# A change to a kernel

A Trainium2 kernel in Tile. Each change is traced through the code before it is run; then its result is given, and at the end why.

## The kernel

This version passes the check below. Parts that the changes do not touch are left out, as marked.

~~~python
import math
from contextlib import ExitStack
import numpy as np
import concourse.bass as bass
import concourse.tile as tile
from concourse import mybir
F32 = mybir.dt.float32
AF = mybir.ActivationFunctionType
ALU = mybir.AluOpType
AX = mybir.AxisListType
PSUM = bass.MemoryType.PSUM
B = 2
C = 512
CC = 4
HW = 1024
NP = 8
# ... lines 17 to 22 left out
    return np.concatenate([v, v], axis=0)
def _column(v):
    out = np.zeros((128, 1), np.float32)
    v = np.asarray(v).reshape(-1)
    if v.size == 1:
        out[:] = v
    else:
        out[: v.size, 0] = v
    return out
def _pack(parts):
    at, n = {}, 0
    for name, a in parts:
        at[name] = (n, a.shape[1])
        n += a.shape[1]
    return np.ascontiguousarray(np.concatenate([a for _, a in parts], axis=1)), at
# ... lines 38 to 43 left out
def constants():
    p = np.arange(128)
    px, py = (p % 32).astype(np.float32), (p // 32).astype(np.float32)
    neg_y = np.stack([-(py + 4.0 * c) for c in range(8)], axis=1).astype(np.float32)
    j = np.arange(64)
    gx, gy = (j % 8).astype(np.float32), (j // 8).astype(np.float32)
    gj = np.zeros((128, 64), np.float32)
    gj[0:16], gj[16:32] = gx, gy
    line = (2.0 * np.arange(32, dtype=np.float32) / np.float32(31) - 1.0).astype(np.float32)
# ... lines 53 to 58 stand in the diff
        ("minus", np.broadcast_to(np.array([0.0, -1.0], np.float32), (128, 2))),
        ("neg_xh", -px[:, None] - np.float32(0.5)),
        ("neg_yh", neg_y - np.float32(0.5)),
        ("gx", np.broadcast_to(gx, (128, 64))),
        ("gy", np.broadcast_to(gy, (128, 64))),
        ("gj", gj),
# ... lines 65 to 75 stand in the diff
    z = np.zeros
    parts = []
    for name in ("bn1_g", "bn1_b", "bn2_g", "bn2_b", "out_b", "mlp_b1", "mlp_b2"):
        parts.append((name, _per_partition(i["L0_conv_" + name])))
    parts.append(("odw", _twice(np.asarray(i["L0_conv_off_dw_w"]).reshape(64, 36))))
    parts.append(("odw_b", _twice(np.asarray(i["L0_conv_off_dw_b"]).reshape(64, 1))))
    for name in ("cpb_b1", "cpb_b3"):
        parts.append((name, _column(i["L0_conv_" + name])))
    for name in ("cpb_b2", "cpb_w3"):
        halves = np.asarray(i["L0_conv_" + name]).reshape(2, 64, 1)
        parts.append((name, np.concatenate([_twice(halves[0]), _twice(halves[1])], axis=1)))
    parts.append(("cpb_w1", np.asarray(i["L0_conv_cpb_w1"]).T))
    for name in ("dw_b", "pw_b", "dc_b", "ln_g", "ln_b", "a_dw_b", "a_pw_b"):
        parts.append((name, _per_partition(i["L1_conv_" + name])))
# ... lines 90 to 96 stand in the diff
        parts.append((name, _per_partition(i["L3_conv_" + name])))
    b_qkv = np.asarray(i["L3_conv_b_qkv"]).reshape(8, 3, 64)
    parts.append(("b_q", _per_partition(b_qkv[:, 0].reshape(-1))))
    parts.append(("b_k", _per_partition(b_qkv[:, 1].reshape(-1))))
    vec, vec_at = _pack(parts)
    cst, cst_at, taps = constants()
    off_pw = np.asarray(i["L0_conv_off_pw_w"])
# ... lines 104 to 110 left out
        for a in range(2):
            pw_all[64 * h : 64 * h + 64, 2 * h + a, :] = off_pw[a][:, None]
    vw = np.asarray(i["L0_conv_vw"])
    vw_stack = z((128, CC, 64), f)
# ... lines 115 to 121 stand in the diff
        "vec": vec,
        "cst": cst,
        "taps": taps,
        "qw": _pair_blocks(np.asarray(i["L0_conv_qw"])),
        "kw": _pair_blocks(np.asarray(i["L0_conv_kw"])),
# ... lines 127 to 147 left out
class Net:
    def __init__(self, ctx, tc, ins, vec_at, cst_at):
        self.tc, self.nc, self.ins = tc, tc.nc, ins
        self.vec_at, self.cst_at = vec_at, cst_at
        self.keep = ctx.enter_context(tc.tile_pool(name="keep", bufs=1))
        self.x = self.keep.tile([128, B, CC, HW], F32, name="x_all", tag="x_all")
        self.vec_t = self.load("vec", self.keep)
        self.cst_t = self.load("cst", self.keep)
    def load_x(self):
        for b in range(B):
            for cc in range(CC):
                queue = (self.nc.sync, self.nc.gpsimd)[cc % 2]
                rows = slice(128 * cc, 128 * cc + 128)
                queue.dma_start(out=self.x[:, b, cc, :], in_=self.ins["x"][b, rows, :])
    def load(self, name, pool):
        src = self.ins[name]
        t = pool.tile(list(src.shape), F32, name=name + "_t", tag=name)
        self.nc.sync.dma_start(out=t, in_=src)
        return t
# ... lines 167 to 171 left out
    def vec(self, name, i=0, rows=slice(None)):
        at = self.vec_at[name][0] + i
        return self.vec_t[rows, at : at + 1]
    def vecs(self, name):
        at, n = self.vec_at[name]
        return self.vec_t[:, at : at + n]
# ... lines 178 to 219 stand in the diff
    xnT = simT.rearrange("p (b q) (h c) -> p b (q h) c", b=B, c=C)
    with ExitStack() as ctx:
        w = net.pool(ctx, "qkv_w")
        ps = net.psum(ctx, "qkv_ps", 8)
        qw, kw, vw = (net.load(n, w) for n in ("qw", "kw", "vw"))
        pw_feat, pw_all = net.load("pw_feat", w), net.load("pw_all", w)
# ... lines 226 to 229 left out
        def bank(name):
            return ps.tile([128, 512], F32, name=name, tag="ps")
        with ExitStack() as part:
# ... lines 233 to 238 left out
            for p in range(NP):
                b, cc = divmod(p, CC)
                xn = tmp.tile([128, HW], F32, name="xn", tag="xn")
# ... lines 242 to 253 left out
                for q in range(2):
                    pt = bank("pt")
# ... lines 256 to 292 left out
                wts = tmp.tile([128, 8, 512], F32, name="wts", tag="wts", bufs=1)
                hx = tmp.tile([128, 512], F32, name="hx", tag="hx")
                t = tmp.tile([128, 512], F32, name="ht", tag="ht")
                hat(nc, hx, t, grid[0], net.cst("neg_xh"))
                for c in range(8):
                    t = tmp.tile([128, 512], F32, name="ht", tag="ht")
# ... lines 299 to 363 left out
            pos = tmp.tile([32, 64, 32], F32, name="pos", tag="pos")
# ... lines 365 to 377 left out
def biased_scores(net, q_pad, kbd, feat, w2, simT):
    nc = net.nc
    with ExitStack() as ctx:
        ctx.enter_context(net.tc.manual_schedule(engines={mybir.EngineType.PE}))
        small = net.pool(ctx, "cpb_w", 1)
        first = net.pool(ctx, "cpb_ab", 4)
# ... lines 384 to 386 left out
        ps_h = net.psum(ctx, "cpb_ps_h", 3)
# ... lines 388 to 403 left out
        parts = {}
# ... lines 405 to 439 left out
                ph = ps_h.tile([128, HW], F32, name="ph", tag="ph")
# ... lines 441 to 451 left out
            lo = lows.tile([128, HW], F32, name="lo", tag="lo")
            nc.scalar.activation(lo, phs[0], AF.Relu, bias=b2_lo)
            hi = highs.tile([128, HW], F32, name="hi", tag="hi")
# ... lines 455 to 457 left out
        def last_layer(sim, j, sums, n):
            for t in range(2):
                nc.tensor.matmul(
# ... lines 461 to 465 left out
                    skip_group_check=True,
                )
        def scores(p):
            sim = ps_sim.tile([128, HW], F32, name="sim", tag="sim")
            for n in range(2):
                for t in range(2):
                    nc.tensor.matmul(
# ... lines 473 to 477 left out
                        skip_group_check=True,
# ... lines 479 to 486 left out
        for p, j in groups:
# ... lines 488 to 492 left out
            for t in range(2):
                pair = [hidden(2 * p + t, j + k, t == 1 and k == 1) for k in range(2)]
                sums.append(second_layer(pair))
                if pending is not None:
                    last_layer(sim, pending[1], pending[2], t)
            if j == 0:
                if pending is not None:
                    store(pending[0], sim)
                sim = scores(p)
            pending = (p, j, sums)
# ... lines 503 to 653 stand in the diff
                    )
                else:
# ... lines 656 to 726 stand in the diff
            nc.vector.tensor_reduce(pooled[:, cc, 0:1], src, AX.X, ALU.max)
            nc.vector.tensor_reduce(pooled[:, cc, 1:2], src, AX.X, ALU.add)
            nc.vector.tensor_scalar(
                pooled[:, cc, 1:2], pooled[:, cc, 1:2], 1.0 / HW, None, ALU.mult
            )
            nc.vector.tensor_scalar(
# ... lines 733 to 735 left out
                net.vec("a_dw_b", cc),
                ALU.mult,
                ALU.add,
            )
        pg = bank("pg")
        for oc in range(CC):
# ... lines 742 to 748 stand in the diff
                )
        gs = tmp.tile([128, CC, 2], F32, name="gs", tag="gs")
        nc.vector.tensor_tensor(
            gs,
            pg[:, : 2 * CC].rearrange("p (c t) -> p c t", t=2),
# ... lines 754 to 780 stand in the diff
        nc.vector.tensor_copy(whole, inside)
        nc.vector.tensor_copy(first, whole)
        nc.vector.tensor_tensor(above, first, inside, ALU.is_gt)
# ... lines 784 to 790 stand in the diff
        nc.vector.tensor_tensor(away, at, first, ALU.subtract)
        near = []
        for k in range(2):
            t = new(f"near{k}")
            nc.scalar.activation(t, away, AF.Abs, bias=net.cst("minus")[:, k : k + 1])
            nc.scalar.activation(t, t, AF.Relu, bias=1.0, scale=-1.0)
            near.append(t)
        for k in range(4):
            dy, dx = divmod(k, 2)
# ... lines 800 to 899 stand in the diff
    nc.vector.tensor_scalar(pos, pos, 0.0, 10.0, ALU.max, ALU.mult)
    nc.vector.tensor_tensor(out, pos, tmp, ALU.add)
def layer2(net):
    nc, x = net.nc, net.x
    with ExitStack() as ctx:
        w = net.pool(ctx, "l2_w")
        tmp = net.pool(ctx, "l2_tmp", 2)
        ps = net.psum(ctx, "l2_ps", 6)
# ... lines 908 to 910 left out
        ones = w.tile([128, 128], F32, name="ones2", tag="ones2")
        nc.gpsimd.memset(ones, 1.0)
        def bank(name):
            return ps.tile([128, 512], F32, name=name, tag="ps")
# ... lines 915 to 976 left out
                norm = tmp.tile([128, 512], F32, name="norm", tag="norm")
# ... lines 978 to 989 left out
def layer3(net, out):
    nc, x = net.nc, net.x
    ident = net.cst("ident")
    scale = 64**-0.5
    with ExitStack() as ctx:
        w = net.pool(ctx, "l3_w")
        act = net.pool(ctx, "l3_act", 1)
        tmp = net.pool(ctx, "l3_tmp", 2)
        ps = net.psum(ctx, "l3_ps", 2)
        def banks(name):
            return ps.tile([128, HW], F32, name=name, tag="two")
# ... lines 1001 to 1011 left out
        mean = w.tile([128, B, CC], F32, name="mean", tag="mean")
# ... lines 1013 to 1040 left out
        add = w.tile([128, B, CC], F32, name="add", tag="add")
# ... lines 1042 to 1045 left out
        for b in range(B):
# ... lines 1047 to 1117 left out
            with net.tc.manual_schedule(engines={mybir.EngineType.PE}):
                ahead = probabilities(0, 0)
                for at_step, (hp, n, i) in enumerate(steps):
# ... lines 1121 to 1131 left out
                            pt = ps.tile([128, 512], F32, name="pt", tag="pt")
# ... lines 1133 to 1145 left out
                    po = ps.tile([128, 512], F32, name="po", tag="po")
                    for t in range(8):
                        for r, aT in zip((0, 64), aTs):
                            c0 = 128 * hp + r
                            nc.tensor.matmul(
# ... lines 1151 to 1155 left out
                                skip_group_check=True,
                            )
                    nc.vector.tensor_copy(o[:, hp, half(n)], po)
            for oc in range(CC):
# ... lines 1160 to 1169 left out
                y = tmp.tile([128, HW], F32, name="y", tag="y")
                nc.vector.scalar_tensor_tensor(
                    y, pf, net.vec("b_out", oc), x[:, b, oc, :], ALU.add, ALU.add
                )
                nc.sync.dma_start(out=out[b, 128 * oc : 128 * oc + 128, :], in_=y)
def program(tc, ins, out, vec_at, cst_at):
# ... lines 1176 to 1183 stand in the diff
    import concourse.bacc as _bacc
    from concourse.bass_utils import run_bass_kernel_spmd as _run
    arrays, vec_at, cst_at = layouts(inputs)
    nc = _bacc.Bacc("TRN2", target_bir_lowering=False, num_devices=1)
    ins = {
# ... lines 1189 to 1196 left out
~~~

## The check

Each version is built for the chip and then run in the instruction-level simulator with its race detector on. The run must end, and the outputs must be finite and agree with the reference within bounds. A version can fail by a data race, a semaphore race, a deadlock, NaN or inf, wrong values, a read of memory that it has not written, or a refusal by the build. The simulator fills memory that was never written with NaN and refuses most reads of bytes that still belong to an earlier tile. Tile gives a tile its slot at its first write; tiles of one tag take their slots in the order in which the code first writes them, while other ready work may be reordered; a deadlock over slots is found when the kernel is built.

## Change 1, to the kernel above

~~~diff
--- before.py
+++ after.py
@@ -53,6 +53,12 @@
     groups = np.zeros((128, 128), np.float32)
     for g in range(8):
         groups[16 * g : 16 * g + 16, 16 * g : 16 * g + 16] = 1.0 / 16
+    y, x = np.divmod(np.arange(HW), 32)
+    taps = np.zeros((HW, 9, 2), np.float32)
+    for k in range(9):
+        taps[:, k, 0] = y + k // 3 - 1
+        taps[:, k, 1] = x + k % 3 - 1
+    taps = taps.reshape(8, 128, 18).transpose(1, 0, 2).reshape(128, 144)
     parts = [
         ("ident", np.eye(128, dtype=np.float32)),
         ("groups", groups),
@@ -65,11 +71,6 @@
         ("line", np.broadcast_to(line, (128, 32))),
     ]
     packed, at = _pack(parts)
-    y, x = np.divmod(np.arange(HW), 32)
-    taps = np.zeros((18, HW), np.float32)
-    for k in range(9):
-        taps[2 * k] = y + k // 3 - 1
-        taps[2 * k + 1] = x + k % 3 - 1
     return packed, at, taps
 def layouts(i):
     f = np.float32
@@ -90,7 +91,10 @@
     dw = np.asarray(i["L1_conv_dw_w"]).reshape(2, 128, 9)
     parts.append(("dw", np.concatenate([dw[0], dw[1]], axis=1)))
     parts.append(("a_dw", _per_partition(np.asarray(i["L1_conv_a_dw_w"])[:, 0, 1, 1])))
-    parts.append(("off_b", _column(i["L1_conv_off_b"])))
+    off_b = np.zeros((128, 1), np.float32)
+    for r in (0, 32):
+        off_b[r : r + 18, 0] = np.asarray(i["L1_conv_off_b"])
+    parts.append(("off_b", off_b))
     parts.append(("bq", _column(i["L2_conv_bq"])))
     parts.append(("gamma", _column(i["L2_conv_gamma"])))
     for name in ("gn_scale", "gn_bias", "b_out"):
@@ -115,7 +119,7 @@
     for g in range(8):
         vw_stack[64 * (g % 2) : 64 * (g % 2) + 64, g // 2] = vw[g].T
     off_w = np.asarray(i["L1_conv_off_w"]).reshape(18, CC, 128, 9).transpose(2, 1, 3, 0)
-    dc_w = np.asarray(i["L1_conv_dc_w"]).reshape(C, CC, 128, 9).transpose(2, 1, 3, 0)
+    dc_w = np.asarray(i["L1_conv_dc_w"]).reshape(C, CC, 128, 9).transpose(2, 3, 1, 0)
     qkv = np.asarray(i["L3_conv_W_qkv"]).reshape(C, 8, 3, 64)
     arrays = {
         "x": np.asarray(i["x"]).reshape(B, C, HW),
@@ -178,42 +182,67 @@
     def cst(self, name, rows=slice(None)):
         at, n = self.cst_at[name]
         return self.cst_t[rows, at : at + n]
-    def pool(self, ctx, name, bufs=1):
-        return ctx.enter_context(self.tc.tile_pool(name=name, bufs=bufs))
-    def psum(self, ctx, name, bufs=1):
-        return ctx.enter_context(self.tc.tile_pool(name=name, bufs=bufs, space=PSUM))
+    def pool(self, ctx, name, bufs=1, **kw):
+        return ctx.enter_context(self.tc.tile_pool(name=name, bufs=bufs, **kw))
+    def psum(self, ctx, name, bufs=1, **kw):
+        return ctx.enter_context(self.tc.tile_pool(name=name, bufs=bufs, space=PSUM, **kw))
 def half(n):
     return slice(512 * n, 512 * n + 512)
+def weave(main, aside, first=0, every=1):
+    for i, _ in enumerate(main):
+        if i >= first and (i - first) % every == 0:
+            next(aside, None)
+    for _ in aside:
+        pass
 def hat(nc, out, tmp, src, neg_at):
     nc.scalar.activation(tmp, src, AF.Abs, bias=neg_at)
     nc.scalar.activation(out, tmp, AF.Relu, bias=1.0, scale=-1.0)
-def layer0(net):
-    nc, x = net.nc, net.x
+def layers0and1(net):
+    nc = net.nc
     bn = 1.0 / math.sqrt(1.0 + 1e-5)
-    with ExitStack() as l0:
-        sim_pool = net.pool(l0, "l0_sim")
+    s2 = net.keep.tile([128, CC], F32, name="s2", tag="s2")
+    nc.vector.tensor_scalar(s2, net.vecs("bn2_g"), bn, None, ALU.mult)
+    with ExitStack() as later:
+        scores = ExitStack()
+        sim_pool = net.pool(scores, "l0_sim", side="right")
         simT = sim_pool.tile([128, NP, HW], F32, name="simT", tag="simT")
         vbd = sim_pool.tile([128, NP, 128], F32, name="vbd", tag="vbd")
         out_w = net.load("out_w", sim_pool)
-        s2 = sim_pool.tile([128, CC], F32, name="s2", tag="s2")
-        nc.vector.tensor_scalar(s2, net.vecs("bn2_g"), bn, None, ALU.mult)
         with ExitStack() as l0a:
             big = net.pool(l0a, "l0_q")
             q_pad = big.tile([128, NP, 34, 34], F32, name="q_pad", tag="q_pad")
             kbd = big.tile([128, NP, 128], F32, name="kbd", tag="kbd")
-            dram = l0a.enter_context(
-                net.tc.tile_pool(name="cpb_dram", bufs=1, space=bass.MemoryType.DRAM)
-            )
+            dram = net.pool(l0a, "cpb_dram", space=bass.MemoryType.DRAM)
             feat = dram.tile([32, 2048], F32, name="feat_d", tag="feat_d")
             w2 = net.load("w2", big)
             queries_keys_values(net, bn, simT, q_pad, kbd, vbd, feat)
             biased_scores(net, q_pad, kbd, feat, w2, simT)
+        later.enter_context(net.tc.manual_schedule(engines={mybir.EngineType.PE}))
         with ExitStack() as l0b:
-            wts = net.pool(l0b, "l0_mlp_w")
-            mlp_w1 = net.load("mlp_w1", wts)
-            mlp_w2 = net.load("mlp_w2", wts)
-            softmax_values(net, simT, vbd, out_w)
-            mlp(net, s2, mlp_w1, mlp_w2)
+            mlp = Mlp(net, l0b, s2)
+            soft = net.pool(scores, "att_tmp", 2, side="right")
+            with ExitStack() as ctx:
+                ps = net.psum(ctx, "att_ps", 4)
+                for _ in softmax_values(net, 0, simT, vbd, soft, ps):
+                    pass
+            mlp.open_psum(l0b)
+            with ExitStack() as ctx:
+                ps = net.psum(ctx, "att_ps1", 1)
+                project(net, 0, simT, out_w, mlp.bank)
+                weave(mlp.run(0), softmax_values(net, 1, simT, vbd, soft, ps), 1, 3)
+                project(net, 1, simT, out_w, mlp.bank)
+            scores.close()
+            features = Features(net, later)
+            with ExitStack() as ctx:
+                ps = net.psum(ctx, "ft_ps0", 2)
+                weave(mlp.run(1), features.run(0, ps), 4, 1)
+        with ExitStack() as l1:
+            deform = Deform(net, l1, features)
+            with ExitStack() as ctx:
+                ps = net.psum(ctx, "ft_ps1", 1)
+                weave(deform.run(0), features.run(1, ps), 10, 2)
+            for _ in deform.run(1):
+                pass
 def queries_keys_values(net, bn, simT, q_pad, kbd, vbd, feat):
     nc, x = net.nc, net.x
     ident = net.cst("ident")
@@ -503,151 +532,172 @@
         for n in range(2):
             last_layer(sim, pending[1], pending[2], n)
         store(NP - 1, sim)
-def softmax_values(net, simT, vbd, out_w):
+def softmax_values(net, b, simT, vbd, tmp, ps):
+    nc = net.nc
+    ident = net.cst("ident")
+    def banks(name):
+        return ps.tile([128, HW], F32, name=name, tag="two")
+    def attention(p):
+        pt = banks("pt").rearrange("p (h j) -> p h j", j=64)
+        for c in range(8):
+            nc.tensor.transpose(
+                pt[:, 2 * c : 2 * c + 2, :].rearrange("p h j -> p (h j)"),
+                simT[:, p, 128 * c : 128 * c + 128],
+                ident,
+            )
+        m = tmp.tile([128, 16], F32, name="m", tag="m")
+        nc.vector.tensor_reduce(m, pt, AX.X, ALU.max)
+        e = tmp.tile([128, 16, 64], F32, name="e", tag="e")
+        nc.vector.tensor_tensor(e, pt, m.unsqueeze(2).to_broadcast([128, 16, 64]), ALU.subtract)
+        nc.scalar.activation(e, e, AF.Exp)
+        s = tmp.tile([128, 16], F32, name="s", tag="s")
+        nc.vector.tensor_reduce(s, e, AX.X, ALU.add)
+        nc.vector.reciprocal(s, s)
+        nc.vector.tensor_tensor(e, e, s.unsqueeze(2).to_broadcast([128, 16, 64]), ALU.mult)
+        return e
+    def values(p, e):
+        pb = banks("pb")
+        for c in range(8):
+            nc.tensor.transpose(
+                pb[:, 128 * c : 128 * c + 128],
+                e[:, 2 * c : 2 * c + 2, :].rearrange("p h j -> p (h j)"),
+                ident,
+            )
+        at = tmp.tile([128, HW], F32, name="at", tag="at")
+        nc.scalar.copy(at, pb)
+        return at
+    def product(p, at):
+        po = banks("po")
+        for n in range(2):
+            nc.tensor.matmul(
+                po[:, half(n)], lhsT=vbd[:, p, :], rhs=at[:, half(n)], start=True, stop=True
+            )
+        nc.vector.tensor_copy(simT[:, p, :], po)
+    first = CC * b
+    ahead = attention(first)
+    yield
+    for p in range(first, first + CC):
+        now = ahead
+        if p + 1 < first + CC:
+            ahead = attention(p + 1)
+            yield
+        at = values(p, now)
+        yield
+        product(p, at)
+        yield
+def project(net, b, simT, out_w, bank):
     nc, x = net.nc, net.x
-    ident = net.cst("ident")
-    with ExitStack() as ctx:
-        tmp = net.pool(ctx, "att_tmp", 2)
-        ps_t = net.psum(ctx, "att_ps_t", 2)
-        ps_o = net.psum(ctx, "att_ps_o", 4)
-        for p in range(NP):
-            b, cc = divmod(p, CC)
-            pt = ps_t.tile([128, 16, 64], F32, name="pt", tag="pt")
-            for c in range(8):
-                nc.tensor.transpose(
-                    pt[:, 2 * c : 2 * c + 2, :].rearrange("p h j -> p (h j)"),
-                    simT[:, p, 128 * c : 128 * c + 128],
-                    ident,
-                )
-            m = tmp.tile([128, 16], F32, name="m", tag="m")
-            nc.vector.tensor_reduce(m, pt, AX.X, ALU.max)
-            e = tmp.tile([128, 16, 64], F32, name="e", tag="e")
-            nc.vector.tensor_tensor(e, pt, m.unsqueeze(2).to_broadcast([128, 16, 64]), ALU.subtract)
-            nc.scalar.activation(e, e, AF.Exp)
-            s = tmp.tile([128, 16], F32, name="s", tag="s")
-            nc.vector.tensor_reduce(s, e, AX.X, ALU.add)
-            nc.vector.reciprocal(s, s)
-            nc.vector.tensor_tensor(e, e, s.unsqueeze(2).to_broadcast([128, 16, 64]), ALU.mult)
-            pb = ps_t.tile([128, HW], F32, name="pb", tag="pt")
-            for c in range(8):
-                nc.tensor.transpose(
-                    pb[:, 128 * c : 128 * c + 128],
-                    e[:, 2 * c : 2 * c + 2, :].rearrange("p h j -> p (h j)"),
-                    ident,
-                )
-            at = tmp.tile([128, HW], F32, name="at", tag="at")
-            nc.scalar.copy(at, pb)
-            for n in range(2):
-                po = ps_o.tile([128, 512], F32, name="po", tag="po")
-                nc.tensor.matmul(po, lhsT=vbd[:, p, :], rhs=at[:, half(n)], start=True, stop=True)
-                nc.vector.tensor_copy(simT[:, p, half(n)], po)
-            if cc == CC - 1:
-                for oc in range(CC):
-                    for n in range(2):
-                        po = ps_o.tile([128, 512], F32, name="po", tag="po")
-                        for k in range(CC):
-                            nc.tensor.matmul(
-                                po,
-                                lhsT=out_w[:, k, 128 * oc : 128 * oc + 128],
-                                rhs=simT[:, CC * b + k, half(n)],
-                                start=(k == 0),
-                                stop=(k == CC - 1),
-                            )
-                        xt = x[:, b, oc, half(n)]
-                        nc.vector.scalar_tensor_tensor(
-                            xt, po, net.vec("out_b", oc), xt, ALU.add, ALU.add
-                        )
-def mlp(net, s2, mlp_w1, mlp_w2):
-    nc, x = net.nc, net.x
-    with ExitStack() as ctx:
-        xp = net.pool(ctx, "mlp_x", 2)
-        hp = net.pool(ctx, "mlp_h", 20)
-        ps_h = net.psum(ctx, "mlp_ps_h", 4)
-        ps_o = net.psum(ctx, "mlp_ps_o", 4)
-        for t in range(4):
-            b, n = divmod(t, 2)
-            xn = xp.tile([128, CC, 512], F32, name="xn2", tag="xn2")
+    for oc in range(CC):
+        for n in range(2):
+            po = bank("po")
+            for k in range(CC):
+                nc.tensor.matmul(
+                    po,
+                    lhsT=out_w[:, k, 128 * oc : 128 * oc + 128],
+                    rhs=simT[:, CC * b + k, half(n)],
+                    start=(k == 0),
+                    stop=(k == CC - 1),
+                )
+            xt = x[:, b, oc, half(n)]
+            nc.vector.scalar_tensor_tensor(xt, po, net.vec("out_b", oc), xt, ALU.add, ALU.add)
+class Mlp:
+    LAG = 2
+    def __init__(self, net, ctx, s2):
+        self.net, self.s2 = net, s2
+        w = net.pool(ctx, "mlp_w")
+        self.xp = net.pool(ctx, "mlp_x", 2)
+        self.hp = net.pool(ctx, "mlp_h", self.LAG + 3)
+        self.w1, self.w2 = net.load("mlp_w1", w), net.load("mlp_w2", w)
+    def open_psum(self, ctx):
+        self.acc = self.net.psum(ctx, "mlp_acc", 1)
+        self.ps = self.net.psum(ctx, "mlp_ps", 2)
+    def bank(self, name):
+        return self.ps.tile([128, 512], F32, name=name, tag="ps")
+    def run(self, b):
+        net, nc, x = self.net, self.net.nc, self.net.x
+        for n in range(2):
+            xn = self.xp.tile([128, CC, 512], F32, name="xn2", tag="xn2")
             for cc in range(CC):
                 nc.vector.tensor_scalar(
                     xn[:, cc, :],
                     x[:, b, cc, half(n)],
-                    s2[:, cc : cc + 1],
+                    self.s2[:, cc : cc + 1],
                     net.vec("bn2_b", cc),
                     ALU.mult,
                     ALU.add,
                 )
+            accs = [
+                self.acc.tile([128, 512], F32, name="acc", tag=f"acc{oc}") for oc in range(CC)
+            ]
             hs = []
+            def add(m):
+                for oc in range(CC):
+                    nc.tensor.matmul(
+                        accs[oc],
+                        lhsT=self.w2[:, m, 128 * oc : 128 * oc + 128],
+                        rhs=hs[m],
+                        start=(m == 0),
+                        stop=(m == 15),
+                    )
             for m in range(16):
-                ph = ps_h.tile([128, 512], F32, name="ph", tag="ph")
+                ph = self.bank("ph")
                 for k in range(CC):
                     nc.tensor.matmul(
                         ph,
-                        lhsT=mlp_w1[:, k, 128 * m : 128 * m + 128],
+                        lhsT=self.w1[:, k, 128 * m : 128 * m + 128],
                         rhs=xn[:, k, :],
                         start=(k == 0),
                         stop=(k == CC - 1),
                     )
-                h = hp.tile([128, 512], F32, name="h", tag="h")
+                h = self.hp.tile([128, 512], F32, name="h", tag="h")
                 nc.scalar.activation(h, ph, AF.Gelu, bias=net.vec("mlp_b1", m))
                 hs.append(h)
+                if m >= self.LAG:
+                    add(m - self.LAG)
+                yield
+            for m in range(16 - self.LAG, 16):
+                add(m)
             for oc in range(CC):
-                po = ps_o.tile([128, 512], F32, name="po", tag="po")
-                for m in range(16):
-                    nc.tensor.matmul(
-                        po,
-                        lhsT=mlp_w2[:, m, 128 * oc : 128 * oc + 128],
-                        rhs=hs[m],
-                        start=(m == 0),
-                        stop=(m == 15),
-                    )
                 xt = x[:, b, oc, half(n)]
                 nc.vector.scalar_tensor_tensor(
-                    xt, po, net.vec("mlp_b2", oc), xt, ALU.add, ALU.add
-                )
-def layer1(net):
-    nc = net.nc
-    with ExitStack() as ctx:
-        w = net.pool(ctx, "l1_w")
-        off_w = net.load("off_w", w)
-        taps = net.load("taps", w)
-        dc_w = w.tile([128, CC, 9, C], F32, name="dc_w_t", tag="dc_w")
-        for cc in range(CC):
-            nc.sync.dma_start(out=dc_w[:, cc, :, :], in_=net.ins["dc_w"][:, cc, :, :])
-        ones = w.tile([128, 128], F32, name="ones", tag="ones")
-        nc.gpsimd.memset(ones, 1.0 / C)
-        d_pad = w.tile([128, CC, 34, 34], F32, name="d_pad", tag="d_pad")
-        nc.gpsimd.memset(d_pad, 0.0)
-        gate = w.tile([128, B, CC], F32, name="gate", tag="gate")
-        pos = w.tile([18, 2, 512], F32, name="pos18", tag="pos18")
-        dram = ctx.enter_context(
-            net.tc.tile_pool(name="l1_dram", bufs=B, space=bass.MemoryType.DRAM)
+                    xt, accs[oc], net.vec("mlp_b2", oc), xt, ALU.add, ALU.add
+                )
+SHIFTS = (35, 36, 69, 70)
+FIRSTS = 34 * 30 + 31
+class Features:
+    def __init__(self, net, ctx):
+        self.net, nc = net, net.nc
+        w = net.pool(ctx, "ft_w", side="right")
+        self.tmp = net.pool(ctx, "ft_tmp", side="right")
+        self.small = net.pool(ctx, "ft_small", B, side="right")
+        self.ctx = ctx
+        self.dram = net.pool(ctx, "l1_dram", B, space=bass.MemoryType.DRAM)
+        self.pw_w, self.a_pw_w, self.off_w, self.taps = (
+            net.load(n, w) for n in ("pw_w", "a_pw_w", "off_w", "taps")
         )
-        for b in range(B):
-            corners = dram.tile([FIRSTS, 4 * C], F32, name="corners", tag="corners")
-            features(net, b, d_pad, corners, gate, off_w, taps, pos)
-            deform(net, b, d_pad, corners, gate, dc_w, ones, pos)
-SHIFTS = (0, 1, 32, 33)
-FIRSTS = HW - 33
-def features(net, b, d_pad, corners, gate, off_w, taps, pos):
-    nc, x = net.nc, net.x
-    ident = net.cst("ident")
-    with ExitStack() as ctx:
-        tmp = net.pool(ctx, "ft")
-        ps = net.psum(ctx, "ft_ps", 8)
-        pw_w, a_pw_w = net.load("pw_w", tmp), net.load("a_pw_w", tmp)
+        self.x_pad = w.tile([128, 34, 34], F32, name="x_pad", tag="x_pad")
+        nc.gpsimd.memset(self.x_pad, 0.0)
+        self.d_pad, self.corners, self.gate, self.idx, self.wts = {}, {}, {}, {}, {}
+    def run(self, b, ps):
+        net, nc, x, tmp = self.net, self.net.nc, self.net.x, self.tmp
+        ident = net.cst("ident")
         def bank(name):
             return ps.tile([128, 512], F32, name=name, tag="ps")
-        x_pad = tmp.tile([128, 2, 34, 34], F32, name="x_pad", tag="x_pad")
-        nc.gpsimd.memset(x_pad, 0.0)
+        pads = net.pool(self.ctx, f"ft_pad{b}", side="right")
+        d_pad = pads.tile([128, CC, 34, 34], F32, name="d_pad", tag="d_pad")
+        nc.gpsimd.memset(d_pad, 0.0)
+        self.d_pad[b] = d_pad
+        corners = self.dram.tile([FIRSTS, 4 * C], F32, name="corners", tag="corners")
+        self.corners[b] = corners
         dw = tmp.tile([128, 2, 32, 32], F32, name="dw", tag="dw")
         for cc in range(2):
             nc.scalar.copy(
-                x_pad[:, cc, 1:33, 1:33], x[:, b, cc, :].rearrange("p (y x) -> p y x", x=32)
+                self.x_pad[:, 1:33, 1:33], x[:, b, cc, :].rearrange("p (y x) -> p y x", x=32)
             )
             acc = dw[:, cc, :, :]
             for t in range(9):
                 ky, kx = divmod(t, 3)
-                view = x_pad[:, cc, ky : ky + 32, kx : kx + 32]
+                view = self.x_pad[:, ky : ky + 32, kx : kx + 32]
                 if t == 0:
                     nc.vector.tensor_scalar(
                         acc, view, net.vec("dw", 9 * cc), net.vec("dw_b", cc), ALU.mult, ALU.add
@@ -656,71 +706,83 @@
                     nc.vector.scalar_tensor_tensor(
                         acc, view, net.vec("dw", 9 * cc + t), acc, ALU.mult, ALU.add
                     )
+        yield
+        self.channel_gate(b, bank)
+        yield
         flat = dw.rearrange("p c y x -> p c (y x)")
-        dT = tmp.tile([128, 8, C], F32, name="dT", tag="dT")
         for oc in range(CC):
-            d = tmp.tile([128, HW], F32, name="d", tag="d", bufs=2)
             stats = tmp.tile([128, 2, nc.vector.BN_STATS_DIM], F32, name="stats", tag="stats", bufs=2)
             for n in range(2):
                 pd = bank("pd")
                 for k in range(2):
                     nc.tensor.matmul(
                         pd,
-                        lhsT=pw_w[:, k, 128 * oc : 128 * oc + 128],
+                        lhsT=self.pw_w[:, k, 128 * oc : 128 * oc + 128],
                         rhs=flat[:, k, half(n)],
                         start=(k == 0),
                         stop=(k == 1),
                     )
-                nc.scalar.activation(d[:, half(n)], pd, AF.Identity, bias=net.vec("pw_b", oc))
-                nc.vector.bn_stats(stats[:, n, :], d[:, half(n)])
+                d = d_pad[:, oc, 1 + 16 * n : 17 + 16 * n, 1:33]
+                nc.scalar.activation(
+                    d,
+                    pd.rearrange("p (y x) -> p y x", x=32),
+                    AF.Identity,
+                    bias=net.vec("pw_b", oc),
+                )
+                nc.vector.bn_stats(stats[:, n, :], d)
+                yield
             mv = tmp.tile([128, 2], F32, name="mv", tag="mv", bufs=2)
             nc.vector.bn_aggr(mv, stats)
             rstd = tmp.tile([128, 1], F32, name="rstd", tag="rstd", bufs=2)
             nc.vector.tensor_scalar(rstd, mv[:, 1:2], 1e-5, None, ALU.add)
             nc.scalar.activation(rstd, rstd, AF.Sqrt)
             nc.vector.reciprocal(rstd, rstd)
+            d = d_pad[:, oc, 1:33, 1:33]
             nc.vector.tensor_scalar(d, d, mv[:, 0:1], rstd, ALU.subtract, ALU.mult)
-            nc.gpsimd.tensor_copy(
-                d_pad[:, oc, 1:33, 1:33], d.rearrange("p (y x) -> p y x", x=32)
-            )
-            for g in range(2):
-                pt = bank("pt")
-                for c in range(4):
-                    at = 512 * g + 128 * c
-                    nc.tensor.transpose(pt[:, 128 * c : 128 * c + 128], d[:, at : at + 128], ident)
-                nc.scalar.copy(
-                    dT[:, 4 * g : 4 * g + 4, 128 * oc : 128 * oc + 128],
-                    pt.rearrange("p (c k) -> p c k", k=128),
-                )
+        yield
         rows = corners.rearrange("r (s c) -> r s c", c=C)
-        for s, shift in enumerate(SHIFTS):
-            last = FIRSTS - 896 + shift
-            nc.sync.dma_start(out=rows[: 128 - shift, s, :], in_=dT[shift:, 0, :])
-            nc.sync.dma_start(
-                out=rows[128 - shift : 896 - shift, s, :].rearrange("(t p) c -> p t c", p=128),
-                in_=dT[:, 1:7, :],
-            )
-            nc.sync.dma_start(out=rows[896 - shift :, s, :], in_=dT[:last, 7, :])
-        for n in range(2):
-            po = bank("po")
-            for t in range(9):
-                ky, kx = divmod(t, 3)
-                for cc in range(CC):
+        flat = d_pad.rearrange("p c y x -> p c (y x)")
+        for c in range(9):
+            pt = bank("pt")
+            for oc in range(CC):
+                nc.tensor.transpose(
+                    pt[:, 128 * oc : 128 * oc + 128], flat[:, oc, 128 * c : 128 * c + 128], ident
+                )
+            dT = tmp.tile([128, C], F32, name="dT", tag="dT", bufs=3)
+            nc.scalar.copy(dT, pt)
+            for s, shift in enumerate(SHIFTS):
+                lo, hi = max(0, shift - 128 * c), min(128, FIRSTS + shift - 128 * c)
+                at = 128 * c - shift
+                nc.sync.dma_start(out=rows[at + lo : at + hi, s, :], in_=dT[lo:hi, :])
+            if c % 2 == 1:
+                yield
+        po = bank("po")
+        for t in range(9):
+            ky, kx = divmod(t, 3)
+            for cc in range(CC):
+                for n in range(2):
                     nc.tensor.matmul(
-                        po[:18, :].rearrange("p (y x) -> p y x", x=32),
-                        lhsT=off_w[:, cc, t, :],
+                        po[32 * n : 32 * n + 18, :].rearrange("p (y x) -> p y x", x=32),
+                        lhsT=self.off_w[:, cc, t, :],
                         rhs=d_pad[:, cc, 16 * n + ky : 16 * n + ky + 16, kx : kx + 32],
                         start=(t == 0 and cc == 0),
                         stop=(t == 8 and cc == CC - 1),
-                    )
-            nc.vector.scalar_tensor_tensor(
-                pos[:, n, :],
-                po[:18, :],
-                net.vec("off_b", rows=slice(0, 18)),
-                taps[:, half(n)],
-                ALU.add,
-                ALU.add,
-            )
+                        skip_group_check=True,
+                    )
+            if t < 8:
+                yield
+        pos = tmp.tile([18, 2, 512], F32, name="pos18", tag="pos18")
+        for n in range(2):
+            rows = slice(32 * n, 32 * n + 18)
+            nc.vector.tensor_scalar(
+                pos[:, n, :], po[rows, :], net.vec("off_b", rows=rows), None, ALU.add
+            )
+        yield
+        self.samples(b, pos, bank)
+    def channel_gate(self, b, bank):
+        net, nc, x, tmp = self.net, self.net.nc, self.net.x, self.tmp
+        gate = self.small.tile([128, CC], F32, name="gate", tag="gate")
+        self.gate[b] = gate
         pooled = tmp.tile([128, 2, 2], F32, name="pooled", tag="pooled")
         for cc in range(2):
             src = x[:, b, 2 + cc, :]
@@ -742,7 +804,7 @@
             for k in range(2):
                 nc.tensor.matmul(
                     pg[:, 2 * oc : 2 * oc + 2],
-                    lhsT=a_pw_w[:, k, 128 * oc : 128 * oc + 128],
+                    lhsT=self.a_pw_w[:, k, 128 * oc : 128 * oc + 128],
                     rhs=pooled[:, k, :],
                     start=(k == 0),
                     stop=(k == 1),
@@ -754,27 +816,27 @@
             net.vecs("a_pw_b").unsqueeze(2).to_broadcast([128, CC, 2]),
             ALU.add,
         )
-        nc.vector.tensor_tensor(gate[:, b, :], gs[:, :, 0], gs[:, :, 1], ALU.add)
-        nc.scalar.activation(gate[:, b, :], gate[:, b, :], AF.Sigmoid)
-def sampling(net, pos, idx, wts):
-    nc = net.nc
-    ident = net.cst("ident")
-    with ExitStack() as ctx:
-        tmp = net.pool(ctx, "smp_tmp")
-        ps = net.psum(ctx, "smp_ps")
-        pp = ps.tile([128, 8, 9, 2], F32, name="pp", tag="pp")
+        nc.vector.tensor_tensor(gate, gs[:, :, 0], gs[:, :, 1], ALU.add)
+        nc.scalar.activation(gate, gate, AF.Sigmoid)
+    def samples(self, b, pos, bank):
+        net, nc, tmp = self.net, self.net.nc, self.tmp
+        ident = net.cst("ident")
+        idx = self.small.tile([128, 8, 9], mybir.dt.int32, name="idx", tag="idx")
+        wts = self.small.tile([128, 8, 9, 4], F32, name="wts", tag="wts")
+        self.idx[b], self.wts[b] = idx, wts
+        pp = bank("pp")
         for c in range(8):
             n, at = divmod(128 * c, 512)
             nc.tensor.transpose(
-                pp[:, c, :, :].rearrange("p k a -> p (k a)"),
-                pos[:, n, at : at + 128],
-                ident[:18, :18],
+                pp[:, 18 * c : 18 * c + 18], pos[:, n, at : at + 128], ident[:18, :18]
             )
         shape = [128, 8, 9, 2]
         def new(name, dtype=F32):
             return tmp.tile(shape, dtype, name=name, tag=name)
         at = new("at")
-        nc.vector.tensor_copy(at, pp)
+        nc.vector.tensor_tensor(
+            at.rearrange("p c k a -> p (c k a)"), pp[:, :144], self.taps, ALU.add
+        )
         inside, first, above = new("inside"), new("first"), new("above")
         whole = new("whole", mybir.dt.int32)
         nc.vector.tensor_scalar(inside, at, 0.0, 30.0, ALU.max, ALU.min)
@@ -784,7 +846,7 @@
         nc.vector.tensor_tensor(first, first, above, ALU.subtract)
         row = tmp.tile([128, 8, 9], F32, name="row", tag="row")
         nc.vector.scalar_tensor_tensor(
-            row, first[:, :, :, 0], 32.0, first[:, :, :, 1], ALU.mult, ALU.add
+            row, first[:, :, :, 0], 34.0, first[:, :, :, 1], ALU.mult, ALU.add
         )
         nc.vector.tensor_copy(idx, row)
         away = new("away")
@@ -800,100 +862,132 @@
             nc.vector.tensor_tensor(
                 wts[:, :, :, k], near[dy][:, :, :, 0], near[dx][:, :, :, 1], ALU.mult
             )
-def deform(net, b, d_pad, corners, gate, dc_w, ones, pos):
-    nc, x = net.nc, net.x
-    ident = net.cst("ident")
-    with ExitStack() as ctx:
-        at = net.pool(ctx, "df_at")
-        idx = at.tile([128, 8, 9], mybir.dt.int32, name="idx", tag="idx")
-        wts = at.tile([128, 8, 9, 4], F32, name="wts", tag="wts")
-        sampling(net, pos, idx, wts)
-        got = net.pool(ctx, "df_got", 4)
-        sp = net.pool(ctx, "df_smp", 2)
-        tmp = net.pool(ctx, "df_tmp", 2)
-        ps_acc = net.psum(ctx, "df_acc", 1)
-        ps_s = net.psum(ctx, "df_s", 2)
-        ps_t = net.psum(ctx, "df_t", 2)
-        for n in range(2):
-            def sample(k):
-                out = sp.tile([128, CC, 512], F32, name="smp", tag="smp")
-                for q in range(4):
-                    c = 4 * n + q
-                    g = got.tile([128, 4, C], F32, name="got", tag="got")
-                    nc.gpsimd.indirect_dma_start(
-                        out=g.rearrange("p s c -> p (s c)"),
-                        out_offset=None,
-                        in_=corners[:, :],
-                        in_offset=bass.IndirectOffsetOnAxis(ap=idx[:, c, k : k + 1], axis=0),
-                    )
-                    t = tmp.tile([128, C], F32, name="mix", tag="mix", bufs=3)
-                    nc.scalar.activation(t, g[:, 0, :], AF.Copy, scale=wts[:, c, k, 0:1])
-                    for s in range(1, 4):
-                        nc.vector.scalar_tensor_tensor(
-                            t, g[:, s, :], wts[:, c, k, s : s + 1], t, ALU.mult, ALU.add
-                        )
-                    pt = ps_t.tile([128, CC, 128], F32, name="pt", tag="pt")
-                    for cc in range(CC):
-                        nc.tensor.transpose(
-                            pt[:, cc, :], t[:, 128 * cc : 128 * cc + 128], ident
-                        )
-                    nc.scalar.copy(out[:, :, 128 * q : 128 * q + 128], pt)
-                return out
-            accs = [
-                ps_acc.tile([128, 512], F32, name="acc", tag=f"acc{oc}") for oc in range(CC)
-            ]
-            def convolve(k, smp):
-                for cc in range(CC):
-                    for oc in range(CC):
-                        nc.tensor.matmul(
-                            accs[oc],
-                            lhsT=dc_w[:, cc, k, 128 * oc : 128 * oc + 128],
-                            rhs=smp[:, cc, :],
-                            start=(k == 0 and cc == 0),
-                            stop=(k == 8 and cc == CC - 1),
-                        )
-            ahead = sample(0)
-            for k in range(9):
-                now = ahead
-                if k < 8:
-                    ahead = sample(k + 1)
-                convolve(k, now)
-            dc = tmp.tile([128, CC, 512], F32, name="dc", tag="dc", bufs=1)
-            for oc in range(CC):
-                nc.scalar.activation(
-                    dc[:, oc, :], accs[oc], AF.Identity, bias=net.vec("dc_b", oc)
-                )
-            mean = ps_s.tile([128, 512], F32, name="mean", tag="psm")
-            for oc in range(CC):
-                nc.tensor.matmul(
-                    mean, lhsT=ones, rhs=dc[:, oc, :], start=(oc == 0), stop=(oc == CC - 1)
-                )
-            var = ps_s.tile([128, 512], F32, name="var", tag="psm")
-            for oc in range(CC):
-                nc.vector.tensor_tensor(dc[:, oc, :], dc[:, oc, :], mean, ALU.subtract)
-                sq = tmp.tile([128, 512], F32, name="sq", tag="ht")
-                nc.scalar.activation(sq, dc[:, oc, :], AF.Square)
-                nc.tensor.matmul(var, lhsT=ones, rhs=sq, start=(oc == 0), stop=(oc == CC - 1))
-            rstd = tmp.tile([128, 512], F32, name="rstd", tag="hx")
-            nc.vector.tensor_scalar(rstd, var, 1e-5, None, ALU.add)
-            nc.scalar.activation(rstd, rstd, AF.Sqrt)
-            nc.vector.reciprocal(rstd, rstd)
-            for oc in range(CC):
-                t = dc[:, oc, :]
-                nc.vector.tensor_tensor(t, t, rstd, ALU.mult)
-                nc.scalar.activation(
-                    t, t, AF.Sigmoid, bias=net.vec("ln_b", oc), scale=net.vec("ln_g", oc)
-                )
-                nc.vector.tensor_tensor(
-                    t.rearrange("p (y x) -> p y x", x=32),
-                    t.rearrange("p (y x) -> p y x", x=32),
-                    d_pad[:, oc, 1 + 16 * n : 17 + 16 * n, 1:33],
-                    ALU.mult,
-                )
-                xt = x[:, b, oc, half(n)]
+class Deform:
+    KEPT = 2
+    def __init__(self, net, ctx, features):
+        self.net, self.f = net, features
+        nc = net.nc
+        w = net.pool(ctx, "df_w")
+        self.got = net.pool(ctx, "df_got", 4)
+        self.sp = net.pool(ctx, "df_smp", 2)
+        self.tmp = net.pool(ctx, "df_tmp", 1)
+        self.wt = net.pool(ctx, "df_wt", 2)
+        self.ps_acc = net.psum(ctx, "df_acc", 1)
+        self.ps_t = net.psum(ctx, "df_t", 2)
+        self.ps_s = net.psum(ctx, "df_s", 1)
+        self.kept = {}
+        for k in range(self.KEPT):
+            t = w.tile([128, CC, C], F32, name="dc_w_t", tag=f"dc_w{k}")
+            nc.sync.dma_start(out=t, in_=net.ins["dc_w"][:, k, :, :])
+            self.kept[k] = t
+        self.ones = w.tile([128, 128], F32, name="ones", tag="ones")
+        nc.gpsimd.memset(self.ones, 1.0 / C)
+    def weights(self, k):
+        if k in self.kept:
+            return self.kept[k]
+        t = self.wt.tile([128, CC, C], F32, name="dc_w_t", tag="dc_w")
+        self.net.nc.sync.dma_start(out=t, in_=self.net.ins["dc_w"][:, k, :, :])
+        return t
+    def run(self, b):
+        net, nc, x = self.net, self.net.nc, self.net.x
+        ident = net.cst("ident")
+        corners, idx, wts = self.f.corners[b], self.f.idx[b], self.f.wts[b]
+        def sample(n, k, q, out):
+            c = 4 * n + q
+            g = self.got.tile([128, 4, C], F32, name="got", tag="got")
+            nc.gpsimd.indirect_dma_start(
+                out=g.rearrange("p s c -> p (s c)"),
+                out_offset=None,
+                in_=corners[:, :],
+                in_offset=bass.IndirectOffsetOnAxis(ap=idx[:, c, k : k + 1], axis=0),
+            )
+            t = g[:, 0, :]
+            nc.scalar.activation(t, t, AF.Copy, scale=wts[:, c, k, 0:1])
+            for s in range(1, 4):
                 nc.vector.scalar_tensor_tensor(
-                    xt, t, gate[:, b, oc : oc + 1], xt, ALU.add, ALU.mult
-                )
+                    t, g[:, s, :], wts[:, c, k, s : s + 1], t, ALU.mult, ALU.add
+                )
+            pt = self.ps_t.tile([128, CC, 128], F32, name="pt", tag="pt")
+            for cc in range(CC):
+                nc.tensor.transpose(pt[:, cc, :], t[:, 128 * cc : 128 * cc + 128], ident)
+            nc.scalar.copy(out[:, :, 128 * q : 128 * q + 128], pt)
+        def new():
+            return self.sp.tile([128, CC, 512], F32, name="smp", tag="smp")
+        taps = [(n, k) for n in range(2) for k in range(9)]
+        ahead, w_ahead = new(), self.weights(0)
+        for q in range(4):
+            sample(0, 0, q, ahead)
+        norm = None
+        for at, (n, k) in enumerate(taps):
+            now, w = ahead, w_ahead
+            if k == 0:
+                accs = [
+                    self.ps_acc.tile([128, 512], F32, name="acc", tag=f"acc{oc}")
+                    for oc in range(CC)
+                ]
+            if at + 1 < len(taps):
+                ahead, w_ahead = new(), self.weights(taps[at + 1][1])
+            for cc in range(CC):
+                for oc in range(CC):
+                    nc.tensor.matmul(
+                        accs[oc],
+                        lhsT=w[:, cc, 128 * oc : 128 * oc + 128],
+                        rhs=now[:, cc, :],
+                        start=(k == 0 and cc == 0),
+                        stop=(k == 8 and cc == CC - 1),
+                    )
+                if at + 1 < len(taps):
+                    sample(*taps[at + 1], cc, ahead)
+                if norm is not None:
+                    next(norm, None)
+                yield
+            if k == 8:
+                norm = self.normalize(b, n, accs)
+                next(norm)
+        for _ in norm:
+            pass
+    def normalize(self, b, n, accs):
+        net, nc, x = self.net, self.net.nc, self.net.x
+        d_pad, gate = self.f.d_pad[b], self.f.gate[b]
+        dc = self.tmp.tile([128, CC, 512], F32, name="dc", tag="dc")
+        for oc in range(CC):
+            nc.scalar.activation(dc[:, oc, :], accs[oc], AF.Identity, bias=net.vec("dc_b", oc))
+        yield
+        mean = self.ps_s.tile([128, 512], F32, name="mean", tag="psm")
+        for oc in range(CC):
+            nc.tensor.matmul(
+                mean, lhsT=self.ones, rhs=dc[:, oc, :], start=(oc == 0), stop=(oc == CC - 1)
+            )
+        yield
+        for oc in range(CC):
+            nc.vector.tensor_tensor(dc[:, oc, :], dc[:, oc, :], mean, ALU.subtract)
+        yield
+        var = self.ps_s.tile([128, 512], F32, name="var", tag="psm")
+        for oc in range(CC):
+            sq = self.tmp.tile([128, 512], F32, name="sq", tag="sq", bufs=2)
+            nc.scalar.activation(sq, dc[:, oc, :], AF.Square)
+            nc.tensor.matmul(
+                var, lhsT=self.ones, rhs=sq, start=(oc == 0), stop=(oc == CC - 1)
+            )
+            yield
+        rstd = self.tmp.tile([128, 512], F32, name="rstd", tag="rstd")
+        nc.vector.tensor_scalar(rstd, var, 1e-5, None, ALU.add)
+        nc.scalar.activation(rstd, rstd, AF.Sqrt)
+        nc.vector.reciprocal(rstd, rstd)
+        for oc in range(CC):
+            t = dc[:, oc, :]
+            nc.vector.tensor_tensor(t, t, rstd, ALU.mult)
+            nc.scalar.activation(
+                t, t, AF.Sigmoid, bias=net.vec("ln_b", oc), scale=net.vec("ln_g", oc)
+            )
+            nc.vector.tensor_tensor(
+                t.rearrange("p (y x) -> p y x", x=32),
+                t.rearrange("p (y x) -> p y x", x=32),
+                d_pad[:, oc, 1 + 16 * n : 17 + 16 * n, 1:33],
+                ALU.mult,
+            )
+            xt = x[:, b, oc, half(n)]
+            nc.vector.scalar_tensor_tensor(xt, t, gate[:, oc : oc + 1], xt, ALU.add, ALU.mult)
 def delu(nc, out, tmp, pos):
     nc.vector.tensor_scalar(tmp, pos, 0.0, None, ALU.min)
     nc.scalar.activation(tmp, tmp, AF.Exp, scale=10.0)
@@ -1176,8 +1270,7 @@
     with ExitStack() as ctx:
         net = Net(ctx, tc, ins, vec_at, cst_at)
         net.load_x()
-        layer0(net)
-        layer1(net)
+        layers0and1(net)
         layer2(net)
         layer3(net, out)
 def kernel(**inputs):
~~~

### Trace

1. Hunks in diff order.
- `taps` becomes [128, 144] and is built earlier.
- `off_b` is placed at rows 0-17 and 32-49.
- `dc_w` is now ordered (128, 9, CC, C).
- `pool`/`psum` take keywords; `weave` is new.
- `layers0and1` replaces two layers. It uses `side="right"` pools, `s2` in `keep`, and `manual_schedule` on PE.
- `softmax_values` becomes a generator over tag "two"; `project` is split out.
- `Mlp` keeps accumulators `acc0..3`, tag "ps" and `LAG + 3` h slots.
- `Features` has one `x_pad`, `d_pad` per batch, new `SHIFTS`/`FIRSTS`, the corner rows, the offset conv in one bank, and `samples`.
- `Deform` streams weights and has a generator `normalize`.
- `program` calls the merged function.

2. PSUM has 8 banks; do they suffice?
- `att_ps` is 4 tiles of 4 KiB, so 8 banks, and it closes before `mlp.open_psum`.
- Then `acc0..3` take 4, `mlp_ps` 2 and `att_ps1` 2: 8.
- Then `ft_ps0` takes 2 in place of `att_ps1`: 8.
- Deform takes 4 + 2 + 1, and `ft_ps1` 1: 8.

Each phase fits exactly.

3. SBUF in the deform phase looks tight, so bytes per partition, rounded to 32.
- keep: x 32768, vec 152 columns 608, cst 491 columns 1984, s2 32: 35392.
- ft_w: 4096 + 4096 + 2592 + 576 + 4640 = 16000.
- ft_tmp: dw 8192, stats/mv/rstd 256, dT 6144, pos 4096, pooled and gs 64, six tiles plus two near of 576 = 4608, row 288: 23648.
- ft_small: 2 × 1472 = 2944. Two pads: 36992.
- Deform: 16896 + 32768 + 16384 + 14336 + 16384 = 96768.

The sum is 211744. The Trainium skill's SBUF page gives about 208 KiB usable, 212992. The old layer1 held 35392 less `s2` (35360), plus 103552 of l1_w, 1440, 32768, 16384 and 22528: about 212032, and it built. The new total is below that. The MLP phase with Features is 35392 + 92160 + 61088 = 188640. Space closes.

4. Are pools closed in stack order? On the right side, `l0_sim` and then `att_tmp` sit in `scores`, which closes before `Features` opens its right pools in `later`. `ft_pad1` opens while Deform's left pools are live, but it lies on the right. `l1` closes left first, then `later` closes right. PSUM pools nest. Per side, the order is last in, first out.

5. Attention slots. For b=1, "two" has one slot. Writes go pt(4), pt(5), pb(4), po(4), pt(6) and so on. pt is freed by the `subtract` on VectorE, pb by `nc.scalar.copy(at, pb)`, po by the copy into `simT`. None of those needs a later PE instruction, so PE program order gives no cycle. `e` has 2 slots: e(p+1) is first written while e(p) lives, and e(p+2) only after `values(p)`. Last trip p=7: no ahead, `values`, `product`. `simT[:, p, :]` is overwritten only after its transposes, a dependency on the same tile. `project(net, 1, ...)` runs after `weave` has drained the aside. Closed.

6. MLP. At m=2, `add(0)` starts the accumulators; a middle trip m=9 adds 7; the tail adds 14 and 15 with `stop`. Live h tiles are m-2..m, three of five slots. n=1 starts `accs` again after VectorE's reads of n=0, which wait on no later PE work. Each `acc{oc}` owns a bank, so no `start` clears a neighbour. `mlp.run(1)` reads x of batch 1 after `project(1)`. Closed.

7. Corner rows: does every gathered row get written? r runs 0..1050, since `FIRSTS` = 34·30 + 31 = 1051, and row = 34·y + x has maximum 1050. For s=0, c=0: lo=35, hi=128, at=-35, rows 0..92. For c=4: lo=0, hi=128, rows 477..604. For c=8: hi = 1051+35-1024 = 62, rows 989..1050. For s=3, c=0: lo=70, rows 0..57; c=8: hi=97, rows 954..1050. Full cover. Transposes read up to flat 1151 of 1156, all set by the memset. Shifts 35, 36, 69, 70 are padded (1,1), (1,2), (2,1), (2,2), which match the order dy, dx. The multiplier 34.0 matches.

8. In-place statistics: `d` is now a strided [128, 16, 32] view passed to `bn_stats`. Does that equal the old 512-element run? The count per partition is still 512, and the output is still one `BN_STATS_DIM` row. The Trainium skill does not say whether a two-level free pattern is accepted there, so this remains the largest open point. The normalisation writes exactly the elements it reads and leaves the zero border alone.

9. Offset conv: two groups in one bank, at `po[32 * n : 32 * n + 18, :]`. Does the second `start` erase the first? The skill's PSUM page makes the cleared region the bank times the written quadrants, and calls groups in different quadrants independent. n=0 writes quadrant 0, n=1 quadrant 1, with M=18 in a 32-column tile. Starts are legal at 0 and 32. Both have K=128, so there is no row-tile clash. The read takes rows 32..49 of `po` with `off_b` rows 32..49, which the new packing fills. Output starts at partition 0; only one tensor input exists. Closed by `off_b[r : r + 18, 0]`.

10. `samples`: transposes fill `pp[:, 18c : 18c+18]`, so the column is 18c + 2k + a. `taps.reshape(8, 128, 18).transpose(1, 0, 2)` gives the same index. Only `pp[:, :144]` is read, one PSUM input with one SBUF input. Border case 31.5: first = 30, away = 1.5, near1 = 0.5, near0 = 0: correct.

11. One-slot `ft_ps1` under PE order: pg, pd, pt, po, pp follow one another, and each is drained by ScalarE or VectorE before the next. `po` lives across eight yields, with no other "ps" tile between. Deform's interleaved matmuls need corners, idx and wts of batch 0 only, complete by then. Aside yields number 24; deform's 72 yields offer 31 calls. No cycle.

12. Deform. at=0: `now` filled by four samples; `ahead`'s first write follows cc=0's matmuls, in the second smp slot. at=1: the slot of tap 0 is reused, its matmuls earlier on PE. Weights: k=0,1 kept; k=2 onward two slots, k+1 loading over k-1. at=8 starts `norm`; at=9 starts `accs` again after the `dc` copies. `norm` takes eight `next` calls to finish, met by at=9 and at=10. at=17: the last `norm` is drained. `t = g[:, 0, :]` is scaled in place, while slices 1..3 stay intact. `mean` is freed by the subtracts before `var` in the single `psm` slot. `dc_w[:, k, :, :]` matches its new transpose.

13. Other orders: batch 0's x is written by Deform while Features(1) reads only batch 1. The single `x_pad` is rewritten at cc=1 after cc=0's taps, tracked within the tile. The gather takes `corners[:, :]`, so it depends on every corner write.

14. Weighing: no certain fault was found. The riskiest new access is the pair of offset groups sharing a bank, closed by the quadrant split. The remaining doubts are the builder's view of `bn_stats` on a 3-D view and the thin SBUF margin, both refusals if they fail. The forecast is a pass.

Verdict before the run: it passes the check (chance of passing: 77 in 100).

### Result

The version passed the check. It also gave the right result on a Trainium2 chip.

## Why change 1 passed

A near version failed with a data race:

~~~text
PsumBankConflict: PSUM bank conflict (core 0): PE WRITE(pp_14130) and the earlier PE WRITE(pp_14130) both use PSUM bank 7, partitions 0-31, and nothing orders them: the earlier instruction is PE instruction #6248 and engine PE is only synchronized with PE instructions through #6236. PSUM collision: two Tensor Engine matmuls from different row tiles (stationary operands at SBUF partitions 0 and 32, tiling mode 32x128) write the same PSUM bank quadrant (partitions 0-127 and 0-127) without ordering. The PE array runs different row tiles of one tiling mode concurrently; on trn2 this is NRT error 1004 (PSUM_COLLISION) at 4 or more fp32 columns per matmul and silently wrong sums at 1-2 columns.
[cut]
~~~

From that version to this one:

~~~diff
--- before.py
+++ after.py
@@ -772,12 +772,9 @@
             if t < 8:
                 yield
-        pos = tmp.tile([64, 512], F32, name="pos18", tag="pos18")
-        for r in (0, 32):
+        pos = tmp.tile([18, 2, 512], F32, name="pos18", tag="pos18")
+        for n in range(2):
+            rows = slice(32 * n, 32 * n + 18)
             nc.vector.tensor_scalar(
-                pos[r : r + 18, :],
-                po[r : r + 18, :],
-                net.vec("off_b", rows=slice(r, r + 18)),
-                None,
-                ALU.add,
+                pos[:, n, :], po[rows, :], net.vec("off_b", rows=rows), None, ALU.add
             )
         yield
@@ -831,9 +828,6 @@
         for c in range(8):
             n, at = divmod(128 * c, 512)
-            r = 32 * n
             nc.tensor.transpose(
-                pp[:, 18 * c : 18 * c + 18],
-                pos[r : r + 18, at : at + 128],
-                ident[r : r + 18, r : r + 18],
+                pp[:, 18 * c : 18 * c + 18], pos[:, n, at : at + 128], ident[:18, :18]
             )
         shape = [128, 8, 9, 2]
~~~

The easiest place to break was `samples`, where eight transposes write one bank tile, `pp = bank("pp")`. The rule comes from the message and the PSUM skill page, which agree: TensorE writes from different row tiles of one tiling mode into one bank and quadrant collide unless ordered.

The row tile follows the SBUF start partition of the operands. In the near version `pos[r : r + 18, at : at + 128]` with `r = 32 * n` started at partition 0 for c = 0 to 3 and at 32 for c = 4 to 7. The message reports exactly that: stationary operands at partitions 0 and 32, two writes to `pp_14130`, bank 7. The pair is likely one transpose on each side of the step from c = 3 to c = 4.

Here `pos` is `[18, 2, 512]`, so both halves start at partition 0. `pos[:, n, at : at + 128]` and `ident[:18, :18]` keep every transpose in one row tile. The move down from rows 32 to 49 happens in the VectorE `tensor_scalar`, which reads `po[rows, :]` and writes `pos[:, n, :]`.

The offset convolution still writes two groups into one bank, but in different quadrants and with all 128 rows contracted, so it has no second row tile. No chip run of the near version is shown.

The trace in hindsight. The forecast was right. The recounts agree: 211744 bytes, 24 yields against 31 calls, corner rows 0 to 1050.

The deciding line was never examined for its real risk. Step 9 asked about row tiles for the offset convolution ("Both have K=128, so there is no row-tile clash"). Step 10 checked only columns and values of the `pp` transposes, not their start partitions, and step 14 therefore named the wrong riskiest access.

The result settles step 14's doubts: the build accepted `bn_stats` on the strided view, and the space fits. Step 3's 152 columns need the width of `cpb_w1`, whose shape is not printed.

To carry over. When a change makes several small transposes or matmuls write one PSUM tile, check that their stationary operands all start at the same SBUF row tile, as well as which output quadrants they touch.
